# A change to a kernel

A Trainium2 kernel in Tile for eight cores. Each change is traced through the code before it is run; then its result is given, and at the end why.

## The inputs

From the reference program:

~~~python
kernel_name = 'mk_seq_postln_d2_jaxref_r8_389827'
~~~

The reference program's inputs, by name, type and shape, before any split over the cores:

~~~text
L0_attn_x: bfloat16 [8, 256, 128]
L0_attn_wave_w: bfloat16 [16, 128]
L0_attn_wave_b: bfloat16 [16]
L0_attn_kernel_w: bfloat16 [512, 128]
L0_attn_kernel_b: bfloat16 [512]
L0_attn_out_w: bfloat16 [128, 128]
L0_ffn_ln_g: bfloat16 [128]
L0_ffn_ln_b: bfloat16 [128]
L0_ffn_abel_w: bfloat16 [128, 128]
L0_ffn_abel_b: bfloat16 [128]
L0_ffn_gate_w_moe: bfloat16 [128, 8]
L0_ffn_gate_b_moe: bfloat16 [8]
L0_ffn_w1: bfloat16 [8, 128, 512]
L0_ffn_b1: bfloat16 [8, 512]
L0_ffn_w2: bfloat16 [8, 512, 128]
L0_ffn_b2: bfloat16 [8, 128]
L0_ffn_gens: bfloat16 [3, 128, 128]
L0_ffn_mix_w: bfloat16 [256, 1]
L0_ffn_mix_b: bfloat16 [1]
L1_attn_qkv_w: bfloat16 [384, 128]
L1_attn_qkv_b: bfloat16 [384]
L1_attn_proj_w: bfloat16 [128, 128]
L1_attn_proj_b: bfloat16 [128]
L1_ffn_Wg: bfloat16 [128, 8]
L1_ffn_W1: bfloat16 [8, 128, 256]
L1_ffn_W2: bfloat16 [8, 128, 256]
L1_ffn_W3: bfloat16 [8, 256, 128]
~~~

## The kernel

This version passes the check below. Parts that the changes do not touch are left out, as marked.

~~~python
import numpy as np
import ml_dtypes
import concourse.bass as bass
from concourse import mybir
F32 = mybir.dt.float32
F16 = mybir.dt.float16
BF = mybir.dt.bfloat16
I16 = mybir.dt.int16
U32 = mybir.dt.uint32
ALU = mybir.AluOpType
ACT = mybir.ActivationFunctionType
AX = mybir.AxisListType
EPS = 1e-5
IF_ENG = (mybir.EngineType.PE, mybir.EngineType.Activation, mybir.EngineType.DVE)
SQ = 6
def input_shard_spec():
    return {"L0_attn_x": (("core_a", "core_b", "hbm"), None, None)}
def _tables():
    p = np.arange(128)
    rho = p % 8
    eye = np.eye(128, dtype=np.float32)
    cols = []
# ... lines 23 to 27 left out
    cols.append(np.tile(np.arange(8, dtype=np.float32), (128, 1)))
# ... lines 29 to 33 left out
    J = np.zeros((96, 8, 8, 32), np.float32)
# ... lines 35 to 49 left out
    J = J.reshape(96, 4, 2, 8, 32).transpose(0, 1, 3, 2, 4)
    JJ = np.concatenate([J.reshape(96, 2048), Jc.reshape(96, 256), Jb.reshape(96, 512)], 1)
    r = np.arange(32)[:, None]
    bb = np.arange(64)[None, :]
    M = np.where(((bb <= r) | (bb >= 33 + r)) & (bb >= 1), 0.0, np.where(bb < 32, -8192.0, 8192.0))
    Q1 = np.concatenate([Q1, np.tile(M[:, None, :], (1, 8, 1)).reshape(32, 512).astype(np.float32)], 1)
    early = np.concatenate([eye.astype(b), np.ascontiguousarray(c32.astype(np.float32)).view(b)], 1)
    return np.ascontiguousarray(early), JJ.astype(b), Q1.astype(b)
def kernel(tc, ins, outs):
# ... lines 59 to 72 left out
    ):
        def A_(shape, dt, name):
            return pA.tile(shape, dt, name=name, tag="A")
        def B_(shape, dt, name):
            return pB.tile(shape, dt, name=name, tag="B")
        def R_(shape, dt, name):
            return pR.tile(shape, dt, name=name, tag="R")
        def C_(shape, dt, name):
            return pC.tile(shape, dt, name=name, tag="C")
        V, S, P, T = nc.vector, nc.scalar, nc.gpsimd, nc.tensor
        def W(shape, dt, name):
            return wp.tile(shape, dt, name=name)
        ones = W([128, 256], BF, "ones")
# ... lines 86 to 126 left out
        S.copy(out=eye16[:], in_=eye)
        e32t = W([128, 128], F32, "e32t")
        S.copy(out=e32t[:], in_=eye)
# ... lines 130 to 139 left out
        lom = c32[:, o + 37:o + 39]
# ... lines 141 to 189 left out
        for _ in range(13):
# ... lines 191 to 195 left out
        V.tensor_copy(out=xT[:], in_=pt[:])
# ... lines 197 to 203 left out
        V.tensor_copy(out=wvT[:], in_=pt[:])
# ... lines 205 to 209 left out
        def rot_steps():
# ... lines 211 to 217 left out
            gnT = wk.tile([128, 3, 128], BF, name="gnT", tag="gnT")
# ... lines 219 to 222 left out
            for k in range(6, 1, -1):
                gk = wk.tile([128, 3, 128], F16, name="gk", tag="gk")
# ... lines 225 to 230 left out
                if k > 2:
                    w16 = wk.tile([128, 3, 128], F16, name="ew", tag="ew")
# ... lines 233 to 235 left out
            ex = wk.tile([128, 3, 128], F32, name="ex", tag="ex")
            V.tensor_add(ex[:], pe[:], ga[:])
            yield
            for s in range(SQ + 1):
                e16 = wk.tile([128, 3, 128], F16, name="e16", tag="ew")
# ... lines 241 to 244 left out
                eT = wk.tile([128, 3, 128], F16, name="eT", tag="gk")
# ... lines 246 to 251 left out
                ex2 = wk.tile([128, 3, 128], F32, name="ex", tag="ex")
# ... lines 253 to 258 left out
            f32_ = wk.tile([128, 128], F32, name="f32_", tag="df")
            P.tensor_add(f32_[:], ex[:, 0], ex[:, 1])
            f2 = wk.tile([128, 128], F32, name="f2", tag="xnp")
            V.tensor_add(f2[:], f32_[:], pe[:])
            f16_ = wk.tile([128, 128], F16, name="f16_", tag="ew")
# ... lines 264 to 266 left out
            fT = wk.tile([128, 128], F16, name="fT", tag="gk")
# ... lines 268 to 271 left out
            f3 = wk.tile([128, 128], F32, name="f3", tag="df")
# ... lines 273 to 289 left out
        for r in range(4):
            T.transpose(pt[:, r], kwn[:, r], eye)
        S.copy(out=kwT[:].rearrange("c h b -> c (h b)"), in_=pt[:].rearrange("c a b -> c (a b)"))
        kwd = W([128, 8, 64], F16, "kwd")
        V.memset(kwd[:, :, 0:1], 0.0)
# ... lines 295 to 303 left out
        def prep_pk(t):
            pk = (A_ if t == 0 else B_)([128, 8, 33], F32, "pk")
            for qi in range(16):
                q = 16 * t + qi
                T.matmul(pk[:], lhsT=xm[:, q], rhs=kwT[:, :, 31 - q:64 - q], start=(qi == 0), stop=False)
            T.matmul(pk[:], lhsT=q1[:, 128 * t:128 * t + 128], rhs=kbn[:], start=False, stop=True)
            S.copy(out=ka[:, t], in_=pk[:])
            V.tensor_copy(out=kab[:, t], in_=pk[:, :, 0::32])
            V.tensor_sub(dk[:, t], ka[:, t, :, 1:33], ka[:, t, :, 0:32])
        fr = W([128, 2, 8], F32, "fr")
        V.tensor_scalar(out=fr[:], in0=th0[:], scalar1=7.5, scalar2=8.5, op0=ALU.mult, op1=ALU.add)
        vv = W([128, 2, 4, 8], F32, "vv")
        V.reciprocal(out=vv[:, :, 0, :], in_=fr[:])
        t15 = W([128, 2, 8], F32, "t15")
        V.tensor_scalar(out=t15[:], in0=th1[:], scalar1=-1.0, scalar2=15.5, op0=ALU.mult, op1=ALU.add)
        for t in range(2):
            V.scalar_tensor_tensor(out=vv[:, t, 1, :], in0=vv[:, t, 0, :], scalar=nlc[:, t:t + 1], in1=t15[:, t, :], op0=ALU.mult, op1=ALU.add)
        V.scalar_tensor_tensor(out=vv[:, :, 2, :], in0=vv[:, :, 0, :], scalar=rho, in1=vv[:, :, 1, :], op0=ALU.mult, op1=ALU.add)
        t16 = W([128, 2, 8], F32, "t16")
        V.tensor_scalar(out=t16[:], in0=t15[:], scalar1=0.5 - 2.0 ** -18, scalar2=None, op0=ALU.add)
        V.scalar_tensor_tensor(out=vv[:, :, 3, :], in0=vv[:, :, 0, :], scalar=-256.0, in1=t16[:], op0=ALU.mult, op1=ALU.add)
        ss = W([128, 2, 4, 3, 8], BF, "ss")
        r1 = W([128, 2, 4, 8], F32, "r1")
        V.tensor_copy(out=ss[:, :, :, 0, :], in_=vv[:])
        V.tensor_sub(r1[:], vv[:], ss[:, :, :, 0, :])
        V.tensor_copy(out=ss[:, :, :, 1, :], in_=r1[:])
# ... lines 330 to 332 left out
        def rstep(n=1):
            for _ in range(n):
                next(rs_it, None)
        def prep_xo():
            for k in range(2):
                for hh in range(2):
                    px = A_([128, 512], F32, "px")
                    T.matmul(px[:], lhsT=xTr[:, 4 * k:4 * k + 4, :].rearrange("c s p -> c (s p)"), rhs=owx[:, 4 * hh:4 * hh + 4, :], start=True, stop=True)
                    S.copy(out=xo[:, k, 4 * hh:4 * hh + 4].rearrange("p a b -> p (a b)"), in_=px[:])
            nc.sync.dma_start(out=xoE[0:8, :], in_=xo[0:1, 0])
            nc.sync.dma_start(out=xoE[8:16, :], in_=xo[127:128, 1])
# ... lines 344 to 346 left out
        for t in range(2):
            T.transpose(pt[:, 128 * t:128 * t + 128], ss[:, t].rearrange("p a b c -> p (a b c)"), eye)
        S.copy(out=sT[:], in_=pt[:])
        fb = W([128, 2, 8, 64], F16, "fb")
        P.tensor_copy(out=fb[:], in_=fr[:].unsqueeze(3).to_broadcast([128, 2, 8, 64]))
        pt = B_([128, 128], BF, "pt")
        T.transpose(pt[:], own[:], eye)
        owT = W([128, 128], BF, "owT")
        S.copy(out=owT[:], in_=pt[:])
        owx = W([128, 8, 128], BF, "owx")
        xTr = W([128, 8, 32], BF, "xTr")
        S.copy(out=xTr[:], in_=xT[:].rearrange("c (p s) -> c s p", s=8))
        P.tensor_mul(owx[:], owT[:].unsqueeze(1).to_broadcast([128, 8, 128]), mhd.unsqueeze(2).to_broadcast([128, 8, 128]))
        rstep()
        kbf = W([32, 8, 64], F16, "kbf")
# ... lines 362 to 364 left out
        V.tensor_scalar(out=fl[:, 0:16], in0=fr[:].rearrange("p t h -> p (t h)"), scalar1=2.0, scalar2=None, op0=ALU.is_lt)
        V.tensor_reduce(out=fl[:, 16:17], in_=fl[:, 0:16], axis=AX.X, op=ALU.max)
        pf = B_([1, 1], F32, "pfl")
        T.matmul(pf[:], lhsT=fl[:, 16:17], rhs=ones[:, 0:1], start=True, stop=True)
        fli = W([1, 1], mybir.dt.int32, "fli")
        V.tensor_copy(out=fli[:], in_=pf[:])
# ... lines 371 to 373 left out
        V.tensor_copy(out=u2[:, :, 0, :], in_=vv[:, :, 1, :])
        V.scalar_tensor_tensor(out=u2[:, :, 1, :], in0=vv[:, :, 0, :], scalar=255.0, in1=vv[:, :, 1, :], op0=ALU.mult, op1=ALU.add)
        n2 = W([128, 2, 2, 8], I16, "n2")
        S.activation(n2[:], u2[:], ACT.Relu)
        n2f = W([128, 2, 2, 8], F32, "n2f")
        V.tensor_scalar(out=n2f[:], in0=n2[:], scalar1=31.0, scalar2=None, op0=ALU.min)
        e2 = W([128, 2, 2, 8], F32, "e2")
        V.tensor_sub(e2[:], n2f[:], u2[:])
        cnt = W([128, 2, 2, 8], F32, "cnt")
        V.scalar_tensor_tensor(out=cnt[:, :, 0, :], in0=e2[:, :, 0, :], scalar=0.0, in1=n2f[:, :, 0, :], op0=ALU.is_lt, op1=ALU.add)
        V.scalar_tensor_tensor(out=cnt[:, :, 1, :], in0=e2[:, :, 1, :], scalar=0.0, in1=n2f[:, :, 1, :], op0=ALU.is_le, op1=ALU.add)
        V.tensor_scalar(out=cnt[:, :, 1, :], in0=cnt[:, :, 1, :], scalar1=-1.0, scalar2=32.0, op0=ALU.mult, op1=ALU.add)
        keep = W([128, 2, 2, 8], F32, "keep")
        V.tensor_scalar(out=keep[:, :, 0, :], in0=e2[:, :, 0, :], scalar1=0.0, scalar2=None, op0=ALU.is_ge)
        V.tensor_scalar(out=keep[:, :, 1, :], in0=e2[:, :, 1, :], scalar1=0.0, scalar2=None, op0=ALU.is_le)
        def prep_nd(t):
            pu = B_([128, 256], F32, "puc")
            T.matmul(pu[:], lhsT=sT[:, 128 * t:128 * t + 128], rhs=jt[:, 2048:2304], start=True, stop=True)
            ncx = wk.tile([128, 256], I16, name="ncx", tag="nt")
            S.activation(ncx[:], pu[:], ACT.Relu)
            ec = wk.tile([128, 256], F16, name="ec", tag="ee")
            V.scalar_tensor_tensor(out=ec[:], in0=ncx[:], scalar=31.0, in1=pu[:], op0=ALU.min, op1=ALU.subtract)
            V.scalar_tensor_tensor(out=ndk[:, t].rearrange("p a b -> p (a b)"), in0=ec[:], scalar=0.0,
                                   in1=dk[:, t].rearrange("p a b -> p (a b)"), op0=ALU.is_lt, op1=ALU.mult)
        def prep_edge(t):
            ts_ = slice(128 * t, 128 * t + 128)
            cn = A_([128, 512], F32, "cn")
            T.matmul(cn[:], lhsT=sT[:, ts_], rhs=jt[:, 2304:2816], start=True, stop=False)
            T.matmul(cn[:], lhsT=q1[:, ts_], rhs=q1[:, 256:768], start=False, stop=True)
            ci = wk.tile([128, 512], I16, name="ci", tag="nt")
            civ = ci[:].rearrange("p (h e b) -> p h e b", h=8, e=2)
            cnv = cn[:].rearrange("p (h e b) -> p h e b", h=8, e=2)
            S.activation(civ[:, :, 0, :], cnv[:, :, 0, :], ACT.Relu)
            S.activation(civ[:, :, 1, :], cnv[:, :, 1, :], ACT.Relu, scale=-1.0, bias=c32t)
            kd = A_([128, 8, 64], F32, "kd")
            T.matmul(kd[:], lhsT=q1[:, ts_], rhs=kbf[:], start=True, stop=False)
            T.matmul(kd[:], lhsT=xT[:, ts_], rhs=kwd[:], start=False, stop=True)
            pr = wk.tile([128, 512], F32, name="pr", tag="pr")
            V.scalar_tensor_tensor(out=pr[:], in0=ci[:], scalar=32.0, in1=kd[:].rearrange("p a b -> p (a b)"), op0=ALU.min, op1=ALU.mult)
            V.tensor_reduce(out=red[:, t], in_=pr[:].rearrange("p (h e b) -> p h e b", h=8, e=2), axis=AX.X, op=ALU.add)
            tm = wk.tile([128, 2, 8], F32, name="tm", tag="tm")
            V.tensor_mul(tm[:, 0], cnt[:, t, 0], kab[:, t, :, 0])
# ... lines 416 to 421 left out
        def stage_edge(t, zp):
            T.matmul(zp, lhsT=edT[:, 128 * t:128 * t + 128], rhs=xoE[:], start=False, stop=True, skip_group_check=True)
        def ln_stats(xr, both):
            st = wk.tile([128, 6], F32, name="st", tag="st")
            mv = wk.tile([128, 2], F32, name="mv", tag="mv")
            V.bn_stats(out=st[:], in_=xr)
            V.bn_aggr(out=mv[:], in_=st[:])
            n = 2 if both else 1
            pv = wk.tile([128, 2], F32, name="pv", tag="pv")
            V.tensor_scalar(out=pv[:, 0:1], in0=mv[:, 1:2], scalar1=EPS, scalar2=None, op0=ALU.add)
            if both:
                V.tensor_scalar(out=pv[:, 1:2], in0=mv[:, 1:2], scalar1=1.0 + EPS, scalar2=EPS * EPS, op0=ALU.mult, op1=ALU.add)
            rs = wk.tile([128, 2], F32, name="rs", tag="rs")
            P.tensor_tensor(out=rs[:, 0:n], in0=pv[:, 0:n], in1=mhalf[:, 0:n], op=ALU.pow)
# ... lines 436 to 439 left out
        def stage_u(t, k):
            ts_ = slice(128 * t, 128 * t + 128)
            uu = []
            for bb in range(2):
                b = 2 * k + bb
                u_ = A_([128, 512], F32, "uu")
                T.matmul(u_[:], lhsT=sT[:, ts_], rhs=jt[:, 512 * b:512 * b + 512], start=True, stop=True)
                uu.append(u_)
            return uu
        def stage_wb(t, k, bb, nd, ww):
            for s2 in range(2):
                s = 4 * k + 2 * bb + s2
                wv = ww[:].rearrange("p (h s q) -> p h s q", h=8, s=2)[:, :, s2, :]
                T.matmul(wv, lhsT=eye16[:], rhs=ka[:, t, :, 0:32], start=True, stop=False)
                T.matmul(wv, lhsT=(dle[:, s] if s < 7 else eye16[:]), rhs=dk[:, t], start=False, stop=False)
                T.matmul(wv, lhsT=deq[:, s], rhs=nd, start=False, stop=True)
        def stage_mat(t, k, uu=None):
            ts_ = slice(128 * t, 128 * t + 128)
            am = wk.tile([128, 8, 4, 32], F16, name="am", tag="am")
            if uu is None:
                uu = stage_u(t, k)
            ww = [A_([128, 512], F32, "ww") for _ in range(2)]
            for bb in range(2):
                stage_wb(t, k, bb, ndk[:, t], ww[bb])
            nt = wk.tile([128, 1024], I16, name="nt", tag="nt")
            w16 = wk.tile([128, 1024], F16, name="w16", tag="w16")
            ee = wk.tile([128, 1024], F16, name="ee", tag="ee")
            for bb in range(2):
                sb = slice(512 * bb, 512 * bb + 512)
                S.activation(nt[:, sb], uu[bb][:], ACT.Relu)
                V.scalar_tensor_tensor(out=ee[:, sb], in0=nt[:, sb], scalar=31.0, in1=uu[bb][:], op0=ALU.min, op1=ALU.subtract)
            for bb in range(2):
                S.copy(out=w16[:, 512 * bb:512 * bb + 512], in_=ww[bb][:])
            ea = ee
            V.tensor_scalar(out=ea[:].bitcast(I16), in0=ee[:].bitcast(I16), scalar1=0x7fff, scalar2=None, op0=ALU.bitwise_and)
            dd = wk.tile([128, 2, 512], F16, name="dd", tag="dd")
            V.tensor_mul(dd[:], ea[:].rearrange("p (b x) -> p b x", b=2), fb[:, t].rearrange("p a b -> p (a b)").unsqueeze(1).to_broadcast([128, 2, 512]))
            gg = dd[:].rearrange("p b x -> p (b x)")
            V.tensor_scalar(out=gg, in0=dd[:].rearrange("p b x -> p (b x)"), scalar1=1.0, scalar2=1.0, op0=ALU.min, op1=ALU.subtract)
            V.tensor_mul(am[:].rearrange("p h (b s) q -> p b h (s q)", b=2), gg.rearrange("p (b h x) -> p b h x", b=2, h=8),
                         w16[:].rearrange("p (b h x) -> p b h x", b=2, h=8))
            return am
        def stage_z(t, k, am, zp):
            ec_ = am[:, :, 0, 0] if k == 0 else am[:, :, 3, 31]
            V.tensor_mul(ec_, ec_, keep[:, t, k])
            aps = B_([128, 8, 128], F16, "aps")
            for h in range(8):
                T.transpose(aps[:, h], am[:, h].rearrange("p s q -> p (s q)"), eye16[:])
            aT = wk.tile([128, 8, 128], F16, name="aT", tag="aT")
            S.copy(out=aT[:].rearrange("p a b -> p (a b)"), in_=aps[:].rearrange("p a b -> p (a b)"))
            for h in range(8):
                T.matmul(zp, lhsT=aT[:, h], rhs=xo[:, k, h], start=(k == 0 and h == 0), stop=False, skip_group_check=True)
        def close_taps():
            rv = nc.values_load(fli[0:1, 0:1], min_val=0, max_val=128, engines=IF_ENG)
            with tc.If(rv > 0):
                for t in range(2):
                    ts_ = slice(128 * t, 128 * t + 128)
                    pk_ = ap_.tile([128, 1024], F16, name="sl0", tag="hs")
                    nd2 = pk_[:, 0:256].rearrange("p (h x) -> p h x", h=8)
# ... lines 499 to 501 left out
                    for k in range(2):
                        am = ap_.tile([128, 8, 4, 32], F16, name="sl1", tag="hs")
                        for bb in range(2):
                            b = 2 * k + bb
                            wk_ = ap_.tile([128, 1024], F16, name="sl2", tag="hs")
# ... lines 507 to 510 left out
                            S.activation(nt, uu[:], ACT.Relu)
                            V.scalar_tensor_tensor(out=ee, in0=nt, scalar=31.0, in1=uu[:], op0=ALU.min, op1=ALU.subtract)
                            V.tensor_scalar(out=ee.bitcast(I16), in0=ee.bitcast(I16), scalar1=0x7fff, scalar2=None, op0=ALU.bitwise_and)
                            V.scalar_tensor_tensor(out=dd, in0=ee, scalar=1.0, in1=fbt, op0=ALU.subtract, op1=ALU.mult)
                            V.tensor_scalar(out=dd, in0=dd, scalar1=1.0, scalar2=0.0, op0=ALU.add, op1=ALU.max)
                            V.scalar_tensor_tensor(out=dd, in0=uu[:], scalar=0.0, in1=dd, op0=ALU.is_ge, op1=ALU.mult)
                            V.scalar_tensor_tensor(out=dd, in0=uu[:], scalar=31.0, in1=dd, op0=ALU.is_le, op1=ALU.mult)
                            ww = R_([128, 512], F32, "ww2")
                            stage_wb(t, k, bb, nd2, ww)
                            V.scalar_tensor_tensor(out=am[:, :, 2 * bb:2 * bb + 2, :].rearrange("p h s q -> p h (s q)"),
                                                   in0=dd.rearrange("p (h x) -> p h x", h=8), scalar=-1.0,
                                                   in1=ww[:].rearrange("p (h x) -> p h x", h=8), op0=ALU.mult, op1=ALU.mult)
                        ec_ = am[:, :, 0, 0] if k == 0 else am[:, :, 3, 31]
                        kp = wk.tile([128, 8], F32, name="kp", tag="kp")
                        V.tensor_scalar(out=kp[:], in0=keep[:, t, k], scalar1=-1.0, scalar2=1.0, op0=ALU.mult, op1=ALU.add)
                        V.tensor_mul(ec_, ec_, kp[:])
                        aps = R_([128, 8, 128], F16, "aps2")
                        for h in range(8):
                            T.transpose(aps[:, h], am[:, h].rearrange("p s q -> p (s q)"), eye16[:])
                        aT = ap_.tile([128, 8, 128], F16, name="sl3", tag="hs")
                        S.copy(out=aT[:].rearrange("p a b -> p (a b)"), in_=aps[:].rearrange("p a b -> p (a b)"))
                        z2 = R_([128, 128], F32, "z2")
                        for h in range(8):
                            T.matmul(z2[:], lhsT=aT[:, h], rhs=xo[:, k, h], start=(h == 0), stop=(h == 7))
                        V.tensor_add(xres[:, t], xres[:, t], z2[:])
        def stage_ln(t, zp):
            X_ = R_ if t == 0 else B_
            ts_ = slice(128 * t, 128 * t + 128)
            xr = wk.tile([128, 128], F32, name="xr", tag="xr")
            V.tensor_add(xr[:], zp, xres[:, t])
            mv, rs = ln_stats(xr[:], True)
            xnp = wk.tile([128, 128], F32, name="xnp", tag="xnp")
            V.tensor_scalar(out=xnp[:], in0=xr[:], scalar1=mv[:, 0:1], scalar2=rs[:, 1:2], op0=ALU.subtract, op1=ALU.mult)
            pt = X_([128, 128], F32, "pt")
            T.transpose(pt[:], xnp[:], eye32)
            V.tensor_scalar(out=xn32[:, ts_], in0=pt[:], scalar1=lng32[:, 0:1], scalar2=lng32[:, 1:2], op0=ALU.mult, op1=ALU.add)
            S.activation(xn16[:, ts_], pt[:], ACT.Identity, scale=lng32[:, 0:1], bias=lng32[:, 1:2])
            V.tensor_scalar(out=x1[:, t], in0=xr[:], scalar1=mv[:, 0:1], scalar2=rs[:, 0:1], op0=ALU.subtract, op1=ALU.mult)
        wds = [W([128, 8], F32, "wd%d" % t) for t in range(2)]
        def gating(t, xT32, g32, gb, X_=None):
            pl = (X_ or B_)([128, 8], F32, "pl")
            lg = wk.tile([128, 8], F32, name="lg", tag="lg")
            T.matmul(pl[:], lhsT=xT32[:, 128 * t:128 * t + 128], rhs=g32[:], start=True, stop=True)
            if gb is not None:
                V.tensor_add(lg[:], pl[:], gb[:])
            else:
                V.tensor_copy(out=lg[:], in_=pl[:])
            m8 = wk.tile([128, 8], F32, name="m8", tag="m8")
            i8 = wk.tile([128, 8], U32, name="i8", tag="i8")
            V.max_with_indices(m8[:], i8[:], lg[:])
            i8f = wk.tile([128, 2], F32, name="i8f", tag="i8f")
            d = wk.tile([128, 1], F32, name="d", tag="d")
            V.tensor_sub(d[:], m8[:, 0:1], m8[:, 1:2])
            th = wk.tile([128, 1], F32, name="th", tag="th")
            S.activation(th[:], d[:], ACT.Tanh, scale=0.5)
            V.tensor_copy(out=i8f[:], in_=i8[:, 0:2])
            w12 = wk.tile([128, 2], F32, name="w12", tag="w12")
            V.tensor_scalar(out=w12[:, 0:1], in0=th[:], scalar1=0.5, scalar2=0.5, op0=ALU.mult, op1=ALU.add)
            V.tensor_scalar(out=w12[:, 1:2], in0=th[:], scalar1=-0.5, scalar2=0.5, op0=ALU.mult, op1=ALU.add)
            oh = wk.tile([128, 2, 8], F32, name="oh", tag="oh")
            for j in range(2):
# ... lines 572 to 575 left out
        def up0(t, e2):
            ts_ = slice(128 * t, 128 * t + 128)
            hs = ap_.tile([128, 2, 4, 128], F16, name="hs", tag="hs")
            for ee_ in range(2):
                ph = A_([128, 512], F32, "ph")
                e = 2 * e2 + ee_
                for k in range(4):
                    pv_ = ph[:, 128 * k:128 * k + 128]
                    T.matmul(pv_, lhsT=w1v[:, e, k, :], rhs=xn16[:, ts_], start=True, stop=False)
                    T.matmul(pv_, lhsT=b1v[:, e, k, :], rhs=ones[:, 0:128], start=False, stop=True)
                S.activation(hs[:, ee_].rearrange("p k q -> p (k q)"), ph[:], ACT.Gelu)
            return hs
        def accum(t, e, ps, init, macc):
            if e == 0 and init is None:
                V.tensor_scalar(out=macc, in0=ps, scalar1=wds[t][:, 0:1], scalar2=None, op0=ALU.mult)
            else:
                V.scalar_tensor_tensor(out=macc, in0=ps, scalar=wds[t][:, e:e + 1], in1=(init if e == 0 else macc), op0=ALU.mult, op1=ALU.add)
        macc = W([128, 2, 128], F32, "macc")
        def down0(t, e2, hs):
            pp = A_([128, 2, 128], F32, "dn")
            for ee_ in range(2):
                e = 2 * e2 + ee_
                ps = pp[:, ee_]
                for k in range(4):
                    T.matmul(ps, lhsT=hs[:, ee_, k], rhs=w2s[:, e, k], start=(k == 0), stop=False, skip_group_check=True)
                T.matmul(ps, lhsT=ones[:, 0:128], rhs=b2s[:, e], start=False, stop=True, skip_group_check=True)
            for ee_ in range(2):
                accum(t, 2 * e2 + ee_, pp[:, ee_], None, macc[:, t])
# ... lines 604 to 606 left out
        def abel(t):
            pa = B_([128, 128], F32, "pab")
            T.matmul(pa[:], lhsT=xn16[:, 128 * t:128 * t + 128], rhs=abw[:], start=True, stop=False)
            T.matmul(pa[:], lhsT=ones[:, 0:128], rhs=abb, start=False, stop=True)
            S.activation(ab[:, t], pa[:], ACT.Gelu)
            jk = wk.tile([128, 128], F32, name="jk", tag="jk")
            V.scalar_tensor_tensor(out=jk[:], in0=ab[:, t], scalar=1.0, in1=mwa[:], op0=ALU.mult, op1=ALU.mult, accum_out=sab[:, t:t + 1])
            V.scalar_tensor_tensor(out=xa[:, t], in0=x1[:, t], scalar=2.0, in1=ab[:, t], op0=ALU.mult, op1=ALU.add)
        x2 = W([128, 2, 128], F32, "x2")
        x2T = W([128, 2, 256], F16, "x2T")
        def mix(t):
            ts_ = slice(128 * t, 128 * t + 128)
            pt = B_([128, 128], F32, "pt")
            T.transpose(pt[:], macc[:, t], eye32)
            mT = wk.tile([128, 128], F32, name="mT", tag="oT")
            S.copy(out=mT[:], in_=pt[:])
            pn = B_([128, 129], F32, "pn")
            T.matmul(pn[:], lhsT=mT[:], rhs=rot[:], start=True, stop=True)
            sm = wk.tile([128, 1], F32, name="sm", tag="sm")
            V.tensor_add(sm[:], pn[:, 128:129], sab[:, t:t + 1])
            th = wk.tile([128, 1], F32, name="th", tag="th")
            S.activation(th[:], sm[:], ACT.Tanh, scale=0.5, bias=mixb32[:])
            if t == 1:
                S.activation(tl[:, 0:1], th[0:1, :], ACT.Exp)
            df = wk.tile([128, 128], F32, name="df", tag="df")
            V.tensor_sub(df[:], pn[:, 0:128], ab[:, t])
            g = wk.tile([128, 1], F32, name="g", tag="d")
            V.tensor_scalar(out=g[:], in0=th[:], scalar1=0.5, scalar2=0.5, op0=ALU.mult, op1=ALU.add)
            xr = wk.tile([128, 128], F32, name="xr", tag="xr")
            V.scalar_tensor_tensor(out=xr[:], in0=df[:], scalar=g[:], in1=xa[:, t], op0=ALU.mult, op1=ALU.add)
            mv, rs = ln_stats(xr[:], False)
            V.tensor_scalar(out=x2[:, t], in0=xr[:], scalar1=mv[:, 0:1], scalar2=rs[:, 0:1], op0=ALU.subtract, op1=ALU.mult)
            pt = B_([128, 128], F32, "pt")
            T.transpose(pt[:], x2[:, t], eye32)
            S.copy(out=x2T[:, 0, ts_], in_=pt[:])
            V.tensor_sub(x2T[:, 1, ts_], pt[:], x2T[:, 0, ts_])
        acc = C_([128, 2, 128], F32, "acc")
        uu00 = stage_u(0, 0)
# ... lines 645 to 649 left out
        prep_xo()
        prep_nd(1)
        rstep()
        m01 = stage_mat(0, 1)
        stage_z(0, 0, m00, zp0)
        rstep()
        m10 = stage_mat(1, 0)
        prep_edge(0)
        stage_z(0, 1, m01, zp0)
        stage_edge(0, zp0)
        rstep()
        zp1 = acc[:, 1]
        m11 = stage_mat(1, 1)
        prep_edge(1)
        close_taps()
        stage_ln(0, zp0)
        stage_z(1, 0, m10, zp1)
        rstep()
        gating(0, xn32, gate32, gateb, R_)
        stage_z(1, 1, m11, zp1)
        stage_edge(1, zp1)
        rstep()
        for c4 in range(4):
            P.memset(bz[:, 1408 * c4:1408 * c4 + 1408], 0.0)
        nc.sync.dma_start(out=b1s[0:1], in_=ins["L0_ffn_b1"][:, :].rearrange("(a e) f -> a e f", a=1))
        nc.sync.dma_start(out=abb[0:1, :], in_=ins["L0_ffn_abel_b"][:].rearrange("(a c) -> a c", a=1))
        nc.sync.dma_start(out=b2s[0:1], in_=ins["L0_ffn_b2"][:, :].rearrange("(a e) f -> a e f", a=1))
        nc.sync.dma_start(out=qvb[0:1, :], in_=ins["L1_attn_qkv_b"][256:384].rearrange("(a c) -> a c", a=1))
        nc.sync.dma_start(out=prb[0:1, :], in_=ins["L1_attn_proj_b"][:].rearrange("(a c) -> a c", a=1))
        qs = W([128, 4, 256], F16, "qs")
        qm = W([128, 4, 256], F16, "qm")
        ks = W([128, 4, 256], F16, "ks")
        va = W([128, 2, 16, 17], F16, "va")
        P.memset(va[:], 1.0)
        mx = W([128, 2, 4, 4, 32], F16, "mx")
        P.memset(mx[:], 0.0)
        x3 = W([128, 2, 128], F32, "x3")
        x3T16 = W([128, 256], F16, "x3T16")
        x3T32 = W([128, 256], F32, "x3T32")
        def qkv(t):
            ts_ = slice(128 * t, 128 * t + 128)
            hi = wk.tile([128, 1024], F16, name="hi", tag="g2")
            for r in (1, 0):
                pq = A_([128, 512], F32, "pq")
                for g in range(4):
                    o_ = pq[:, 128 * g:128 * g + 128]
                    for hl in range(2):
                        T.matmul(o_, lhsT=qkT[:, r, g], rhs=x2T[:, hl, ts_], start=(hl == 0), stop=False)
                    T.matmul(o_, lhsT=qkb[:, r, g], rhs=ones[:, 0:128], start=False, stop=True)
                S.copy(out=hi[:, 512 * r:512 * r + 512], in_=pq[:])
                V.scalar_tensor_tensor(out=(qs if r == 0 else ks)[:, :, ts_], in0=hi[:, 512 * r:512 * r + 512].rearrange("p (g q) -> p g q", g=4), scalar=lom[:, r:r + 1],
                                       in1=pq[:].rearrange("p (g q) -> p g q", g=4), op0=ALU.mult, op1=ALU.add)
            pv_ = B_([128, 128], F32, "pv")
            for hl in range(2):
                T.matmul(pv_[:], lhsT=x2T[:, hl, ts_], rhs=vwT[:], start=(hl == 0), stop=False)
            T.matmul(pv_[:], lhsT=ones[:, 0:128], rhs=qvb, start=False, stop=True)
            S.copy(out=va[:, t, :, 0:8], in_=pv_[:].rearrange("p (h d) -> p h d", h=16))
            V.tensor_sub(va[:, t, :, 8:16], pv_[:].rearrange("p (h d) -> p h d", h=16), va[:, t, :, 0:8])
        mxp = W([128, 2, 2, 4, 4], F16, "mxp")
        def rowmax_part(t, kt, pools):
            ts_ = slice(128 * t, 128 * t + 128)
            for i in range(4):
                sl = slice(32 * i, 32 * i + 32)
                psc = pools[i % len(pools)]([128, 4, 128], F32, "psc")
                for g in range(4):
                    T.matmul(psc[:, g], lhsT=qs[sl, g, ts_], rhs=ks[sl, g, 128 * kt:128 * kt + 128], start=True, stop=True)
                V.tensor_reduce(out=mxp[:, t, kt, :, i:i + 1], in_=psc[:], axis=AX.X, op=ALU.max, negate=True)
        def rowmax(t):
            ts_ = slice(128 * t, 128 * t + 128)
            V.tensor_tensor(out=mx[:, t, :, :, 24:25].rearrange("p g i o -> p g (i o)"), in0=mxp[:, t, 0], in1=mxp[:, t, 1], op=ALU.min)
            pm = B_([128, 4, 128], F16, "pm")
            for g in range(4):
                T.transpose(pm[:, g], mx[:, t, g].rearrange("p a b -> p (a b)"), eye16[:])
            V.tensor_add(qm[:, :, ts_], pm[:], qs[:, :, ts_])
        def att(t):
            ts_ = slice(128 * t, 128 * t + 128)
            po = (R_ if t == 0 else C_)([128, 16, 17], F32, "po")
            for i in range(4):
                sl = slice(32 * i, 32 * i + 32)
                pe_ = wk.tile([128, 4, 2, 128], F16, name="pex", tag="g2")
                for g2 in range(2):
                    pst = A_([128, 2, 2, 128], F32, "pst")
                    for gg in range(2):
                        g = 2 * g2 + gg
                        for kt in range(2):
                            T.matmul(pst[:, gg, kt], lhsT=ks[sl, g, 128 * kt:128 * kt + 128], rhs=qm[sl, g, ts_], start=True, stop=True)
                    S.activation(pe_[:, 2 * g2:2 * g2 + 2], pst[:], ACT.Exp, scale=float(1.0 / np.sqrt(np.float32(8.0))))
                for g in range(4):
                    h = 4 * g + i
                    for kt in range(2):
                        T.matmul(po[:, h, :], lhsT=pe_[:, g, kt], rhs=va[:, kt, h, :], start=(kt == 0), stop=(kt == 1))
            if t == 1:
                S.activation(tl[:, 0:1], pe_[0:1, 3, 1, 0:1], ACT.Silu)
            return po
        def proj(t, po):
            ts_ = slice(128 * t, 128 * t + 128)
            rc = wk.tile([128, 16, 1], F32, name="rc", tag="rc")
            V.reciprocal(out=rc[:], in_=po[:, :, 16:17])
            ol = wk.tile([128, 16, 8], F32, name="ol", tag="jk")
            V.tensor_copy(out=ol[:], in_=po[:, :, 8:16])
            V.tensor_add(ol[:], ol[:], po[:, :, 0:8])
            oo = wk.tile([128, 16, 8], F32, name="oo", tag="oo")
            V.tensor_mul(oo[:], ol[:], rc[:].to_broadcast([128, 16, 8]))
            pt = B_([128, 128], F32, "pt")
            T.transpose(pt[:], oo[:].rearrange("p h d -> p (h d)"), eye32)
            oT = wk.tile([128, 128], F32, name="oT", tag="oT")
            V.tensor_copy(out=oT[:], in_=pt[:])
            pp = B_([128, 128], F32, "pp")
            T.matmul(pp[:], lhsT=oT[:], rhs=prT[:], start=True, stop=False)
            T.matmul(pp[:], lhsT=ones[:, 0:128], rhs=prb, start=False, stop=True)
            xr = wk.tile([128, 128], F32, name="xr", tag="xr")
            V.tensor_add(xr[:], pp[:], x2[:, t])
            mv, rs = ln_stats(xr[:], False)
            V.tensor_scalar(out=x3[:, t], in0=xr[:], scalar1=mv[:, 0:1], scalar2=rs[:, 0:1], op0=ALU.subtract, op1=ALU.mult)
            pt = B_([128, 128], F32, "pt")
            T.transpose(pt[:], x3[:, t], eye32)
            V.tensor_copy(out=x3T32[:, ts_], in_=pt[:])
            S.copy(out=x3T16[:, ts_], in_=pt[:])
        m1v = m1s[:].rearrange("c e (p k) -> c e k p", k=2)
        m2v = m2s[:].rearrange("c e (p k) -> c e k p", k=2)
        def up1(t, e2):
            ts_ = slice(128 * t, 128 * t + 128)
            ph = A_([128, 512], F32, "ph1")
            pg = A_([128, 512], F32, "pg1")
            for m_, w_ in ((ph, m1v), (pg, m2v)):
                for ee_ in range(2):
                    e = 2 * e2 + ee_
                    for k in range(2):
                        o_ = 256 * ee_ + 128 * k
                        T.matmul(m_[:, o_:o_ + 128], lhsT=w_[:, e, k, :], rhs=x3T16[:, ts_], start=True, stop=True)
            sl_ = wk.tile([128, 512], F16, name="sl", tag="ee")
            S.activation(sl_[:], ph[:], ACT.Silu)
            sg = ap_.tile([128, 2, 2, 128], F16, name="sg", tag="hs")
            V.tensor_mul(sg[:].rearrange("p e k q -> p (e k q)"), pg[:], sl_[:])
            return sg
        def down1(t, e2, sg):
            pp = (C_ if e2 % 2 == 0 else R_)([128, 2, 128], F32, "dn")
            for ee_ in range(2):
                e = 2 * e2 + ee_
                ps = pp[:, ee_]
                for k in range(2):
                    T.matmul(ps, lhsT=sg[:, ee_, k], rhs=m3s[:, e, k], start=(k == 0), stop=(k == 1), skip_group_check=True)
            for ee_ in range(2):
                accum(t, 2 * e2 + ee_, pp[:, ee_], x3[:, t], macc[:, t])
        mine = W([128, 2, 128], BF, "mine")
        def fin(t):
            mv, rs = ln_stats(macc[:, t], False)
            V.tensor_scalar(out=mine[:, t], in0=macc[:, t], scalar1=mv[:, 0:1], scalar2=rs[:, 0:1], op0=ALU.subtract, op1=ALU.mult)
        h00 = up0(0, 0)
        abel(0)
        rstep()
        h01 = up0(0, 1)
        stage_ln(1, zp1)
        rstep()
        down0(0, 0, h00)
        h02 = up0(0, 2)
        rstep()
        gating(1, xn32, gate32, gateb)
        down0(0, 1, h01)
        rstep()
        h03 = up0(0, 3)
        down0(0, 2, h02)
        rstep(20)
        h10 = up0(1, 0)
        down0(0, 3, h03)
        abel(1)
        qkT = W([128, 2, 4, 128], BF, "qkT")
        P.memset(qkT[:], 0.0)
        vwT = W([128, 128], BF, "vwT")
        prT = W([128, 128], F32, "prT")
        pt = B_([128, 4, 128], BF, "pt")
        for r in range(3):
            T.transpose(pt[:, r], qkvn[:, r], eye)
        T.transpose(pt[:, 3], prn[:], eye)
        for r in range(2):
            for c3 in range(3):
                V.tensor_copy(out=qkT[:, r].rearrange("c g (i d) -> c g i d", i=4)[:, :, :, 8 * c3:8 * c3 + 8],
                              in_=pt[:, r].rearrange("c (g i d) -> c g i d", g=4, i=4))
        V.tensor_copy(out=vwT[:], in_=pt[:, 2])
        V.tensor_copy(out=prT[:], in_=pt[:, 3])
        qkb = W([128, 2, 4, 128], BF, "qkb")
        P.memset(qkb[:], 0.0)
        P.memset(qkb[0:1, 1].rearrange("c g (i d) -> c g i d", i=4)[:, :, :, 24:25], 1.0)
        for r in range(2):
            for c3 in range(3):
                P.tensor_copy(out=qkb[0:1, r].rearrange("c g (i d) -> c g i d", i=4)[:, :, :, 8 * c3:8 * c3 + 8],
                              in_=qkvb[:, 128 * r:128 * r + 128].rearrange("c (g i d) -> c g i d", g=4, i=4))
        h11 = up0(1, 1)
        mix(0)
        down0(1, 0, h10)
        h12 = up0(1, 2)
        down0(1, 1, h11)
        h13 = up0(1, 3)
        down0(1, 2, h12)
        down0(1, 3, h13)
        mix(1)
        qkv(0)
        rowmax_part(0, 0, [A_])
        qkv(1)
        rowmax_part(0, 1, [C_, B_, B_])
        rowmax(0)
        rowmax_part(1, 0, [C_, B_, B_])
        rowmax_part(1, 1, [C_, B_, B_])
        po0 = att(0)
        rowmax(1)
        proj(0, po0)
        po1 = att(1)
        gating(0, x3T32, wg32, None)
        proj(1, po1)
        g0 = up1(0, 0)
        g1 = up1(0, 1)
        down1(0, 0, g0)
        g2 = up1(0, 2)
        gating(1, x3T32, wg32, None)
        down1(0, 1, g1)
        g3 = up1(0, 3)
        down1(0, 2, g2)
        g10 = up1(1, 0)
        down1(0, 3, g3)
        g11 = up1(1, 1)
        every = [W([128, 8, 128], BF, "every%d" % t) for t in range(2)]
        with tc.collective(replica_groups=[list(range(8))], shared_outs=[every[0][:], every[1][:]], sems=2) as cc:
            recv = list(cc.sems)
            fin(0)
            cc.remote_dma_broadcast_einops(every[0][:], mine[:, 0], remote_sem=recv[0], repeat="R p f -> S p R f")
            cc.wait_inc(recv[0], 16, acquire=[every[0][:]])
            down1(1, 0, g10)
            g12 = up1(1, 2)
            down1(1, 1, g11)
            g13 = up1(1, 3)
            down1(1, 2, g12)
            down1(1, 3, g13)
            fin(1)
            cc.remote_dma_broadcast_einops(every[1][:], mine[:, 1], remote_sem=recv[1], repeat="R p f -> S p R f")
            cc.wait_inc(recv[1], 16, acquire=[every[1][:]])
        for t in range(2):
            eng = nc.sync if t == 0 else nc.scalar
            eng.dma_start(out=out[:, 128 * t:128 * t + 128].rearrange("r p c -> p r c"), in_=every[t][:])
~~~

## The check

Each version is built for the chip and then run in the instruction-level simulator with its race detector on. The run must end, and the outputs must be finite and agree with the reference within bounds. A version can fail by a data race, a semaphore race, a deadlock, NaN or inf, wrong values, a read of memory that it has not written, or a refusal by the build. The simulator fills memory that was never written with NaN and refuses most reads of bytes that still belong to an earlier tile. Tile gives a tile its slot at its first write; tiles of one tag take their slots in the order in which the code first writes them, while other ready work may be reordered; a deadlock over slots is found when the kernel is built. The race detector takes semaphore waits and drains, with what follows from them, as order. Queue order serves between TensorE's matmuls and transposes, except in the row-tile case below; on another engine it does not order a compute instruction's write after an earlier compute instruction's read, whatever the distance. It also counts as data races, when nothing orders them, two engines on one PSUM bank and 32-partition quadrant, reads included; two matmuls from different row tiles of one tiling mode into one bank and quadrant; and two Pool instructions in which different Q7 cores both read or both write the same 16 partitions, the cores being counted from each operand's start partition. A wait on an engine's compute instruction covers its earlier compute instructions. Most reads of SBUF or PSUM bytes last written under another tensor's name are refused, padding included.

## Change 1, to the kernel above

~~~diff
--- before.py
+++ after.py
@@ -692,13 +692,16 @@
             for r in (1, 0):
                 pq = A_([128, 512], F32, "pq")
                 for g in range(4):
-                    o_ = pq[:, 128 * g:128 * g + 128]
+                    T.matmul(pq[:, 128 * g:128 * g + 128], lhsT=qkb[:, r, g], rhs=ones[:, 0:128], start=(g == 0), stop=False, skip_group_check=True)
+                for g in range(4):
                     for hl in range(2):
-                        T.matmul(o_, lhsT=qkT[:, r, g], rhs=x2T[:, hl, ts_], start=(hl == 0), stop=False)
-                    T.matmul(o_, lhsT=qkb[:, r, g], rhs=ones[:, 0:128], start=False, stop=True)
-                S.copy(out=hi[:, 512 * r:512 * r + 512], in_=pq[:])
-                V.scalar_tensor_tensor(out=(qs if r == 0 else ks)[:, :, ts_], in0=hi[:, 512 * r:512 * r + 512].rearrange("p (g q) -> p g q", g=4), scalar=lom[:, r:r + 1],
-                                       in1=pq[:].rearrange("p (g q) -> p g q", g=4), op0=ALU.mult, op1=ALU.add)
+                        T.matmul(pq[:, 128 * g:128 * g + 128], lhsT=qkT[:, r, g], rhs=x2T[:, hl, ts_], start=False, stop=(hl == 1), skip_group_check=True)
+                for f0, f1 in (((0, 2), (2, 4)) if r == 1 else ((0, 4),)):
+                    fs = slice(128 * f0, 128 * f1)
+                    h_ = hi[:, 512 * r + 128 * f0:512 * r + 128 * f1]
+                    S.copy(out=h_, in_=pq[:, fs])
+                    V.scalar_tensor_tensor(out=(qs if r == 0 else ks)[:, f0:f1, ts_], in0=h_.rearrange("p (g q) -> p g q", q=128), scalar=lom[:, r:r + 1],
+                                           in1=pq[:, fs].rearrange("p (g q) -> p g q", q=128), op0=ALU.mult, op1=ALU.add)
             pv_ = B_([128, 128], F32, "pv")
             for hl in range(2):
                 T.matmul(pv_[:], lhsT=x2T[:, hl, ts_], rhs=vwT[:], start=(hl == 0), stop=False)
@@ -708,12 +711,15 @@
         mxp = W([128, 2, 2, 4, 4], F16, "mxp")
         def rowmax_part(t, kt, pools):
             ts_ = slice(128 * t, 128 * t + 128)
-            for i in range(4):
-                sl = slice(32 * i, 32 * i + 32)
-                psc = pools[i % len(pools)]([128, 4, 128], F32, "psc")
+            n = min(4, 2 * len(pools))
+            for i0 in range(0, 4, n):
+                pscs = [pools[(i0 + i) % len(pools)]([128, 4, 128], F32, "psc") for i in range(n)]
                 for g in range(4):
-                    T.matmul(psc[:, g], lhsT=qs[sl, g, ts_], rhs=ks[sl, g, 128 * kt:128 * kt + 128], start=True, stop=True)
-                V.tensor_reduce(out=mxp[:, t, kt, :, i:i + 1], in_=psc[:], axis=AX.X, op=ALU.max, negate=True)
+                    for i in range(n):
+                        sl = slice(32 * (i0 + i), 32 * (i0 + i) + 32)
+                        T.matmul(pscs[i][:, g], lhsT=qs[sl, g, ts_], rhs=ks[sl, g, 128 * kt:128 * kt + 128], start=True, stop=True)
+                for i in range(n):
+                    V.tensor_reduce(out=mxp[:, t, kt, :, i0 + i:i0 + i + 1], in_=pscs[i][:], axis=AX.X, op=ALU.max, negate=True)
         def rowmax(t):
             ts_ = slice(128 * t, 128 * t + 128)
             V.tensor_tensor(out=mx[:, t, :, :, 24:25].rearrange("p g i o -> p g (i o)"), in0=mxp[:, t, 0], in1=mxp[:, t, 1], op=ALU.min)
@@ -724,20 +730,24 @@
         def att(t):
             ts_ = slice(128 * t, 128 * t + 128)
             po = (R_ if t == 0 else C_)([128, 16, 17], F32, "po")
-            for i in range(4):
-                sl = slice(32 * i, 32 * i + 32)
-                pe_ = wk.tile([128, 4, 2, 128], F16, name="pex", tag="g2")
+            for i0 in (0, 2):
+                pes = [wk.tile([128, 4, 2, 128], F16, name="pex", tag="g2") for _ in range(2)]
                 for g2 in range(2):
-                    pst = A_([128, 2, 2, 128], F32, "pst")
+                    psts = [A_([128, 2, 2, 128], F32, "pst") for _ in range(2)]
                     for gg in range(2):
                         g = 2 * g2 + gg
                         for kt in range(2):
-                            T.matmul(pst[:, gg, kt], lhsT=ks[sl, g, 128 * kt:128 * kt + 128], rhs=qm[sl, g, ts_], start=True, stop=True)
-                    S.activation(pe_[:, 2 * g2:2 * g2 + 2], pst[:], ACT.Exp, scale=float(1.0 / np.sqrt(np.float32(8.0))))
-                for g in range(4):
-                    h = 4 * g + i
-                    for kt in range(2):
-                        T.matmul(po[:, h, :], lhsT=pe_[:, g, kt], rhs=va[:, kt, h, :], start=(kt == 0), stop=(kt == 1))
+                            for i in range(2):
+                                sl = slice(32 * (i0 + i), 32 * (i0 + i) + 32)
+                                T.matmul(psts[i][:, gg, kt], lhsT=ks[sl, g, 128 * kt:128 * kt + 128], rhs=qm[sl, g, ts_], start=True, stop=True)
+                    for i in range(2):
+                        S.activation(pes[i][:, 2 * g2:2 * g2 + 2], psts[i][:], ACT.Exp, scale=float(1.0 / np.sqrt(np.float32(8.0))))
+                    for i in range(2):
+                        for g in (2 * g2, 2 * g2 + 1):
+                            h = 4 * g + i0 + i
+                            for kt in range(2):
+                                T.matmul(po[:, h, :], lhsT=pes[i][:, g, kt], rhs=va[:, kt, h, :], start=(kt == 0), stop=(kt == 1))
+            pe_ = pes[1]
             if t == 1:
                 S.activation(tl[:, 0:1], pe_[0:1, 3, 1, 0:1], ACT.Silu)
             return po
@@ -746,8 +756,7 @@
             rc = wk.tile([128, 16, 1], F32, name="rc", tag="rc")
             V.reciprocal(out=rc[:], in_=po[:, :, 16:17])
             ol = wk.tile([128, 16, 8], F32, name="ol", tag="jk")
-            V.tensor_copy(out=ol[:], in_=po[:, :, 8:16])
-            V.tensor_add(ol[:], ol[:], po[:, :, 0:8])
+            V.tensor_reduce(out=ol[:].unsqueeze(3), in_=po[:, :, 0:16].rearrange("p h (l d) -> p h d l", l=2), axis=AX.X, op=ALU.add)
             oo = wk.tile([128, 16, 8], F32, name="oo", tag="oo")
             V.tensor_mul(oo[:], ol[:], rc[:].to_broadcast([128, 16, 8]))
             pt = B_([128, 128], F32, "pt")
@@ -780,7 +789,9 @@
             sl_ = wk.tile([128, 512], F16, name="sl", tag="ee")
             S.activation(sl_[:], ph[:], ACT.Silu)
             sg = ap_.tile([128, 2, 2, 128], F16, name="sg", tag="hs")
-            V.tensor_mul(sg[:].rearrange("p e k q -> p (e k q)"), pg[:], sl_[:])
+            ge_ = wk.tile([128, 512], F16, name="ge", tag="ge")
+            S.copy(out=ge_[:], in_=pg[:])
+            V.tensor_mul(sg[:].rearrange("p e k q -> p (e k q)"), ge_[:], sl_[:])
             return sg
         def down1(t, e2, sg):
             pp = (C_ if e2 % 2 == 0 else R_)([128, 2, 128], F32, "dn")
@@ -844,7 +855,7 @@
         down0(1, 3, h13)
         mix(1)
         qkv(0)
-        rowmax_part(0, 0, [A_])
+        rowmax_part(0, 0, [A_, A_])
         qkv(1)
         rowmax_part(0, 1, [C_, B_, B_])
         rowmax(0)
~~~

### Trace

1. The diff in order.
   - `qkv`: bias matmuls move first, with `start=(g == 0)`. Copy and `scalar_tensor_tensor` for r=1 split into two column halves of one `pq` bank (pool A) and of `hi` (tag "g2").
   - `rowmax_part`: n `psc` tiles at once, matmuls interleaved over row strips 32i, reductions after.
   - `att`: two strips per pass, two `pex` tiles ("g2"), two `pst` tiles (A), `po` matmuls moved inside the `g2` loop.
   - `proj`: copy plus add becomes one `tensor_reduce` over a strided `po` view.
   - `up1`: new tile `ge_`, new tag "ge", ScalarE copy out of `pg`.
   - Call `rowmax_part(0, 0, [A_, A_])`.

2. `qkv` flags. `pq` is 512 fp32 = 2048 bytes, one bank. For r=1, g=0 the bias matmul has start and writes all 128 partitions, columns 0:128. The Trainium skill's PSUM page states that such a matmul clears the written-bits of the whole bank in the quadrants written: here all four. Columns 128:512 therefore have clear bits. g=1, 2 and 3 come with `start=False`, find clear bits, overwrite and set them. Then `qkT[:, r, g]` with hl=0 and hl=1 adds. Sum: bias + high + low, the same three terms as before.

3. Can a later start clear a partial sum? The only start is g=0's, the first write to the tile. Could g=1 be issued ahead of it? All four read the same `qkb` tile, whose memset and copies cover every g, and the same `ones`; nothing in their inputs makes g=1 ready earlier. The `qkT` matmuls overlap their own bias columns and follow them. Matmuls land in issue order, all full-height here, so no row-tile exception arises.

4. Split evacuation. r=1, first half: fs = 0:256, `h_` = hi[:, 512:768], view (2,128); `in1` is pq[:, 0:256] as (2,128); out `ks[:, 0:2, ts_]` is (2,128). Second half: hi[:, 768:1024], `ks[:, 2:4, ts_]`. For r=0: fs = 0:512, hi[:, 0:512], `qs[:, 0:4, ts_]`. All bytes of `ks` and `qs` for this t are written. Can ScalarE copy the second half while VectorE reads the first half of the same bank? That would collide even with reads only. Both go through the one tile `pq`, and the framework orders any same-bank pair of two engines within a tensor, so the accesses serialise. One PSUM input per VectorE instruction holds, since `h_` is SBUF.

5. `rowmax_part` indices. [A_, A_]: n = min(4, 4) = 4, one pass, four tiles of pool A. [C_, B_, B_]: n = min(4, 6) = 4, tiles C, B, B, C. g=0 writes columns 0 of strips 0, 32, 64, 96; g=3 the last column block. Each tile takes only one strip, so two row tiles never meet in one tile. `mxp` columns 0..3 are each written once, and `rowmax` reads all of them.

6. Slots. Pool sizes are in lines left out. Suppose C has one slot: `pscs[3]` cannot start until `pscs[0]` is reduced. In text order `pscs[0][:, 1]` comes after `pscs[3][:, 0]`; is that a cycle? `pscs[0][:, 1]`, `[:, 2]` and `[:, 3]` depend on `qs`, `ks` and a slot already held, not on `pscs[3]`. They are ready work that may pass the blocked write; the reduction then frees C. Tile order within tag C is kept. The same argument frees pool A if it has fewer than four slots. So there is no dependency cycle, though a builder that held the blocked matmul at the head would see one. When C's bank passes from strip 0 to strip 96, the VectorE reduction stands between: it waits for strip 0's matmuls and the new write waits for it.

7. `att`, i0=0: `psts[0]` on strip 0, `psts[1]` on strip 32, four 128-column blocks each: gg=0/kt=0,1 then gg=1/kt=0,1. `pes[i][:, 0:2]` is filled by Exp, and the `po` matmuls for g=0,1 read exactly those. For g2=1 blocks 2:4 and g=2,3. Heads h = 4g + i0 + i: i0=0 gives 0,1,4,5,8,9,12,13; i0=2 gives 2,3,6,7,10,11,14,15. Sixteen heads, each once.

8. Do the `po` starts damage each other? Every head is kt=0 start, then kt=1 stop, next to each other, both ready on the same Exp output. A following head's start clears bits of finished heads, leaving data. `po` matmuls use all 128 rows, and `po` has its own bank.

9. Two `pex` tiles in "g2". If that tag had one slot, `pes[1]`'s first Exp would wait for the last `po` read of `pes[0]`. That needs `psts[0]` of g2=1, and a third A tile. The two earlier A tiles are one read, one held; `uu` and `ww` pairs taken together in `stage_mat` fit a pool larger than two, though its size is hidden. With two "g2" slots, no printed line closes a cycle. `pe_ = pes[1]` leaves [0:1, 3, 1, 0:1] written by g2=1's Exp before Silu reads it.

10. `proj`. `po[:, :, 0:16]` becomes [128, 16, 8, 2] with steps 17, 1, 8 elements; axis X sums l=0 (columns 0:8) and l=1 (8:16): the old high plus low. Output is [128, 16, 8, 1] fp32 in SBUF. One PSUM input, three free dims, all columns written by `po`'s 17-wide matmuls. Column 16 still feeds `rc`.

11. `up1`. `ge_` is written whole by `S.copy` before `tensor_mul` reads it, both [128, 512]. The growth is 1024 bytes per buffer; the total cannot be formed. Rounding `pg` to fp16 costs about 2^-11 relative, below the bf16 of `mine`. Both inputs start at partition 0.

12. No fault follows from the printed lines. The riskiest access is the fourth `psc` tile sharing C with the first; it closes because `pscs[0]`'s remaining matmuls do not depend on it and the reduce then releases the slot. Next is the cleared-bit reliance in `pq`, closed by `start=(g == 0)` issued first. The forecast is a pass, with slot deadlock as the leftover risk.

Verdict before the run: it passes the check (chance of passing: 77 in 100).

### Result

The version passed the check.

## Why change 1 passed

A near version produced NaN or inf:

~~~text
concourse.bass_interp.WorkerFailure: Worker process crashed during simulation: 1 (exit code 1), 2 (exit code 1), 3 (exit code 1), 4 (exit code 1), 5 (exit code 1), 6 (exit code 1), 7 (exit code 1), 8 (exit code 1)
Worker 1 raised bass_rust.NonfiniteError: dt.float32@pst_1751_set:[[512, 128], [1, 512]]_acted has 16 nonfinite elements, 0.0244140625%
(The other workers' errors are in this exception's `raised`, and on stderr.)
~~~

From that version to this one:

~~~diff
--- before.py
+++ after.py
@@ -693,5 +693,5 @@
                 pq = A_([128, 512], F32, "pq")
                 for g in range(4):
-                    T.matmul(pq[:, 128 * g:128 * g + 128], lhsT=qkb[:, r, g], rhs=ones[:, 0:128], start=True, stop=False, skip_group_check=True)
+                    T.matmul(pq[:, 128 * g:128 * g + 128], lhsT=qkb[:, r, g], rhs=ones[:, 0:128], start=(g == 0), stop=False, skip_group_check=True)
                 for g in range(4):
                     for hl in range(2):
~~~

The easiest place to break is the bias-first accumulation in `qkv`. All four bias matmuls of one `pq` tile are issued before any `qkT` matmul, and the later ones use `start=False`, so each column block depends on written-bits set by its own bias matmul. The line that keeps it right is `start=(g == 0)`. The Trainium skill's PSUM page says a `first_mm` matmul clears the bits of the whole 2 KiB bank in the quadrants written, not just its own columns. `pq` is 512 fp32, exactly one bank, so only g=0 clears; g=1 to 3 find clear bits, overwrite and set them, and `qkT` then adds.

The near version had `start=True` for every g. Each start cleared the earlier blocks' bits, so after g=3 only columns 384:512 were still set. For g=0 to 2 the hl=0 matmul then overwrote the bias, and hl=1 added. That drops the bias, including the 1.0 that `qkb[0:1, 1]` puts in row 24 of each `ks` strip, against which `mx` column 24 supplies the negated row maximum. The likely result is scores without their maximum subtracted, and Exp overflowing: the message names `pst`, after activation ("acted"), with 16 nonfinite elements.

The trace in hindsight. The forecast was right. Step 2 decided it, with step 3: one clearing start per bank, then overwrite and add. Step 9 counts the A tiles rightly: `psts[0]` of g2=1 is the third A tile, and once `psts[0]` of g2=0 has been read, its slot can be reused. Step 9's size argument and step 6's slot cases rest on left-out pool sizes; the pass settles both doubts, since a slot deadlock is found at build. Step 4's doubt about two engines in one `pq` bank is settled for this run. Step 3 did not see that losing the bias would surface as an Exp overflow.

To carry over. When bias matmuls for several column blocks of one PSUM bank are moved ahead of the accumulating ones, check that only the first of them starts the group, because on trn2 each start clears the written-bits of the whole bank in the quadrants it writes.
